# A change to a kernel

A Trainium2 kernel in Tile for eight cores. Each change is traced through the code before it is run; then its result is given, and at the end why.

## The reference

~~~python
import numpy as np
import jax
import jax.numpy as jnp
def _softmax(x, axis=-1):
    return jax.nn.softmax(x, axis=axis)
def _gelu(x):
    return jax.nn.gelu(x, approximate=True)
def _silu(x):
    return jax.nn.silu(x)
def _sigmoid(x):
    return jax.nn.sigmoid(x)
def _layernorm(x, axis=-1, eps=1e-05):
    m = jnp.mean(x, axis=axis, keepdims=True)
    v = jnp.var(x, axis=axis, keepdims=True)
    return (x - m) / jnp.sqrt(v + eps)
def _scatter_add(tgt, idx, src, axis=0):
    return tgt.at[idx].add(src)
def _segment_sum(src, seg, n):
    return jax.ops.segment_sum(src, seg, n)
kernel_name = 'mk_xattn_seq_d1_seqx_r2_d48443'
def setup_float32(seed: int=0):
    np.random.seed(seed)
    _w = jnp.asarray
    def _rec_inputs():
        import jax
        import jax.numpy as jnp
        _rk = jax.random.key(0)
        x = -0.000125 + 0.9999 * jax.random.normal(jax.random.fold_in(_rk, 1), (16, 512, 512), jnp.float32)
        _lenS = 512 - jax.random.randint(jax.random.fold_in(_rk, 7), (16,), 0, max(1, 512 // 4) + 1, jnp.int32)
        _lenS2 = 120 - jax.random.randint(jax.random.fold_in(_rk, 8), (16,), 0, max(1, 120 // 4) + 1, jnp.int32)
        _ctx_512P = jax.random.normal(jax.random.fold_in(_rk, 11), (16, 16, 256), jnp.float32)
        _ctx_512c = jax.random.dirichlet(jax.random.fold_in(_rk, 511), 0.3 * jnp.ones((16,), jnp.float32), (16, 120))
        _ctx_512t = jnp.einsum('bsk,bkd->bsd', _ctx_512c, _ctx_512P)
        _ctx_512t = _ctx_512t * jax.lax.rsqrt(jnp.mean(jnp.square(_ctx_512t)) + 1e-12) * 0.953939
        ctx_512 = 0.000227908 + 0.99994 * (_ctx_512t + 0.3 * jax.random.normal(jax.random.fold_in(_rk, 611), (16, 120, 256), jnp.float32))
        return (x, ctx_512)
    x, ctx_512 = _rec_inputs()
    def _L0_xattn_setup():
        import jax, jax.numpy as jnp
        import numpy as np
        B, T, E = (8, 2048, 512)
        M, L = (128, 256)
        EPS = 1e-06
        key = jax.random.key(0)
        ks = jax.random.split(key, 5)
        return {'emb': jax.random.normal(ks[0], (B, T, E), dtype=jnp.float32), 'latent': jax.random.normal(ks[1], (B, M, L), dtype=jnp.float32), 'Wq': jax.random.normal(ks[2], (E, E), dtype=jnp.float32) * (1.0 / np.sqrt(E)), 'bq': jnp.zeros((E,), dtype=jnp.float32), 'Wk': jax.random.normal(ks[3], (L, E), dtype=jnp.float32) * (1.0 / np.sqrt(L)), 'bk': jnp.zeros((E,), dtype=jnp.float32), 'Wv': jax.random.normal(ks[4], (L, E), dtype=jnp.float32) * (1.0 / np.sqrt(L)), 'bv': jnp.zeros((E,), dtype=jnp.float32), 'gamma': jnp.ones((E,), dtype=jnp.float32), 'beta': jnp.zeros((E,), dtype=jnp.float32)}
    _L0_xattn_all = _L0_xattn_setup()
    _L0_xattn_in = {k: v for k, v in _L0_xattn_all.items() if k in ('Wq', 'bq', 'Wk', 'bk', 'Wv', 'bv', 'gamma', 'beta')}
    del _L0_xattn_all
    return {'x': x, 'ctx_512': ctx_512, 'L0_xattn_Wq': _L0_xattn_in['Wq'], 'L0_xattn_bq': _L0_xattn_in['bq'], 'L0_xattn_Wk': _L0_xattn_in['Wk'], 'L0_xattn_bk': _L0_xattn_in['bk'], 'L0_xattn_Wv': _L0_xattn_in['Wv'], 'L0_xattn_bv': _L0_xattn_in['bv'], 'L0_xattn_gamma': _L0_xattn_in['gamma'], 'L0_xattn_beta': _L0_xattn_in['beta']}
def reference_float32(x, ctx_512, L0_xattn_Wq, L0_xattn_bq, L0_xattn_Wk, L0_xattn_bk, L0_xattn_Wv, L0_xattn_bv, L0_xattn_gamma, L0_xattn_beta):
    import jax
    import jax.numpy as jnp
    def _L0_xattn_ref(emb, latent, Wq, bq, Wk, bk, Wv, bv, gamma, beta):
        import jax, jax.numpy as jnp
        import numpy as np
        B, T, E = (8, 2048, 512)
        M, L = (128, 256)
        EPS = 1e-06
        q = jnp.einsum('bte,ef->btf', emb, Wq) + bq
        k = jnp.einsum('bml,le->bme', latent, Wk) + bk
        v = jnp.einsum('bml,le->bme', latent, Wv) + bv
        scale = 1.0 / jnp.sqrt(jnp.asarray(E, dtype=q.dtype))
        w = jnp.einsum('bte,bme->btm', q, k) * scale
        w = jax.nn.softmax(w, axis=1)
        pred = jnp.einsum('btm,bme->bte', w, v)
        x = pred + emb
        mu = jnp.mean(x, axis=-1, keepdims=True)
        var = jnp.var(x, axis=-1, keepdims=True)
        return (x - mu) * jax.lax.rsqrt(var + EPS) * gamma + beta
    x = _L0_xattn_ref(x, ctx_512, L0_xattn_Wq, L0_xattn_bq, L0_xattn_Wk, L0_xattn_bk, L0_xattn_Wv, L0_xattn_bv, L0_xattn_gamma, L0_xattn_beta)
    return x
_drawn_inputs = setup_float32
def setup_float32(seed=0):
    import zlib
    import numpy as np
    out = dict(_drawn_inputs(seed))
    spreads = {'L0_xattn_bq': (0.0, 0.8),
     'L0_xattn_bk': (0.0, 0.572),
     'L0_xattn_bv': (0.0, 0.306),
     'L0_xattn_gamma': (1.0, 0.2),
     'L0_xattn_beta': (0.0, 0.1)}
    factors = {}
    for name, (base, spread) in spreads.items():
        noise = np.random.default_rng([zlib.crc32(name.encode()), seed]).standard_normal(out[name].shape)
        drawn = base * np.exp(spread * noise) if base else spread * noise
        out[name] = jnp.asarray(drawn.astype(out[name].dtype))
    for name, factor in factors.items():
        out[name] = (out[name] * factor).astype(out[name].dtype)
    return out
def setup_inputs():
    return {k: jnp.asarray(v).astype(jnp.bfloat16) for k, v in setup_float32(0).items()}
def reference(**inputs):
    out = reference_float32(**{k: v.astype(jnp.float32) for k, v in inputs.items()})
    return jax.tree.map(lambda v: v.astype(jnp.bfloat16), out)
~~~

## The kernel

This version passes the check below.

~~~python
from concourse import mybir
from concourse.libnrt import (
    PhysicalAddress,
    get_dma_mask_from_physical,
    logical_to_physical_core_id,
)
from concourse.masks import make_identity
BF = mybir.dt.bfloat16
F32 = mybir.dt.float32
ACT = mybir.ActivationFunctionType
ALU = mybir.AluOpType
AX = mybir.AxisListType
ENG = mybir.EngineType
NB = 2
T = 512
E = 512
M = 120
L = 256
P = 128
NJ = T // P
EC = E // P
LC = L // P
NT = NB * NJ
EPS = 1e-6
PARTS = ((384, 128), (256, 256))
HALVES = (slice(0, E // 2), slice(E // 2, E))
SCALE = 1.0 / float(E) ** 0.5
def input_shard_spec():
    ax = ("core_a", "core_b", "hbm")
    return {"x": (ax, None, None), "ctx_512": (ax, None, None)}
def kernel(tc, ins, outs):
    nc = tc.nc
    x, ctx = ins["x"], ins["ctx_512"]
    Wq, Wk, Wv = ins["L0_xattn_Wq"], ins["L0_xattn_Wk"], ins["L0_xattn_Wv"]
    bk, bv = ins["L0_xattn_bk"], ins["L0_xattn_bv"]
    gamma, beta = ins["L0_xattn_gamma"], ins["L0_xattn_beta"]
    out = outs[0]
    V_, S_, PE = nc.vector, nc.scalar, nc.tensor
    with (
        tc.sbuf_pool(name="c", bufs=1) as cp,
        tc.sbuf_pool(name="w", bufs=2) as wp,
        tc.sbuf_pool(name="s", bufs=4) as sp,
        tc.psum_pool(name="pb", bufs=7) as pb,
        tc.psum_pool(name="ps", bufs=1) as pss,
    ):
        ctx_n = cp.tile([M, NB, L], BF, name="ctx_n")
        wk = cp.tile([P, LC, E], BF, name="wk")
        wv = cp.tile([P, LC, E], BF, name="wv")
        xn = [[cp.tile([P, 2, E], BF, name=f"xn{b}_{g}") for g in range(2)] for b in range(NB)]
        rowk = cp.tile([P, E], BF, name="rowk")
        rowv = cp.tile([P, E], BF, name="rowv")
        gam = cp.tile([P, E], BF, name="gam")
        bet = cp.tile([P, E], BF, name="bet")
        ident = cp.tile([P, P], BF, name="ident")
        ones = cp.tile([P, NB * M], BF, name="ones")
        eps = cp.tile([P, 1], F32, name="eps")
        ctxT = cp.tile([P, LC, NB, M], BF, name="ctxT")
        KT = [cp.tile([P, 2, NB, M], BF, name=f"KT{h}") for h in range(2)]
        WqT = cp.tile([P, EC, E], BF, name="WqT")
        A = [cp.tile([P, EC, M], BF, name=f"A{b}") for b in range(NB)]
        xT = [[cp.tile([P, EC, n], BF, name=f"xT{b}{g}") for g, n in enumerate(PARTS[b])] for b in range(NB)]
        Vt = [cp.tile([M, E], BF, name=f"V{b}") for b in range(NB)]
        ys = [cp.tile([P, E], BF, name=f"y{k}") for k in range(NT)]
        wz = cp.tile([P, 256], BF, name="wz")
        make_identity(nc, ident[:])
        xv = [x[b].rearrange("(j p) e -> p j e", p=P) for b in range(NB)]
        def bank(shape, dt=F32):
            return pb.tile(shape, dt, name="bank")
        def evac(eng, dst, src):
            if eng is S_:
                S_.copy(dst, src)
            else:
                V_.tensor_copy(dst, src)
        with tc.manual_schedule(engines={ENG.PE, ENG.DVE, ENG.Activation, ENG.SP}):
            V_.memset(wz[:], 0.0)
            V_.memset(rowk[:].bitcast(F32), 0.0)
            V_.memset(rowv[:].bitcast(F32), 0.0)
            V_.memset(ones[:], 1.0)
            V_.memset(eps[:], EPS)
            dma = nc.sync.dma_start
            dma(out=ctx_n[:], in_=ctx[:, :, :].rearrange("b m l -> m b l"))
            dma(out=wk[:], in_=Wk[:, :].rearrange("(c p) e -> p c e", p=P))
            S_.dma_start(out=rowk[0:1, :], in_=bk[:].unsqueeze(0))
            S_.dma_start(out=rowv[0:1, :], in_=bv[:].unsqueeze(0))
            S_.preload_act_table_set("natural_log_exp_and_others")
            nc.sync.dma_start_transpose(WqT[:], Wq[:, :])
            t0 = 0
            for g, n in enumerate(PARTS[0]):
                nc.sync.dma_start_transpose(xT[0][g][:], x[0, t0:t0 + n, :])
                t0 += n
            dma(out=xn[0][0][:], in_=xv[0][:, 0:2, :])
            dma(out=gam[:], in_=gamma[:].unsqueeze(0).broadcast_to([P, E]))
            dma(out=xn[1][0][:], in_=xv[1][:, 0:2, :])
            dma(out=bet[:], in_=beta[:].unsqueeze(0).broadcast_to([P, E]))
            dma(out=xn[1][1][:], in_=xv[1][:, 2:4, :])
            dma(out=xn[0][1][:], in_=xv[0][:, 2:4, :])
            warm = bank([P, E])
            def warmup(n, cols=E):
                for _ in range(n):
                    PE.matmul(warm[:, :cols], wz[:, 0:P], wz[:, :cols], start=True, stop=True)
            warmup(9, 256)
            pt = bank([P, LC, NB, P], BF)
            for b in range(NB):
                for c in range(LC):
                    PE.transpose(pt[:, c, b, :M], ctx_n[:, b, c * P:(c + 1) * P], ident[:M, :M])
            V_.tensor_copy(ctxT[:], pt[:, :, :, :M])
            def kt(b):
                halves = [bank([P, 2, 256]) for h in range(2)]
                for f in range(EC):
                    PE.matmul(halves[f // 2][:, f % 2, :M], rowk[:, f * P:(f + 1) * P], ones[:, :M],
                              start=(f % 2 == 0), stop=False)
                for f in range(EC):
                    for c in range(LC):
                        PE.matmul(halves[f // 2][:, f % 2, :M], wk[:, c, f * P:(f + 1) * P], ctxT[:, c, b],
                                  start=False, stop=(f % 2 == 1 and c == LC - 1))
                return halves
            def kt_out(b, h, eng, pkt):
                evac(eng, KT[h][:, :, b], pkt[:, :, :M])
            def transposed(src):
                pt = bank([P, EC, 2, P], BF)
                for c in range(EC):
                    for j in range(2):
                        PE.transpose(pt[:, c, j, :], src[:, j, c * P:(c + 1) * P], ident[:])
                return pt[:].rearrange("p c j k -> p c (j k)")
            def a_proj(b, c0, n):
                pa = bank([P, 4, P])
                for q in range(n):
                    c = c0 + q
                    for f in range(EC):
                        PE.matmul(pa[:, q, :M], WqT[:, f, c * P:(c + 1) * P], KT[f // 2][:, f % 2, b],
                                  start=(f == 0), stop=(f == EC - 1))
                return pa[:, :n, :M]
            def a_out(b, c0, eng, pa):
                dst = A[b][:, c0:c0 + pa.shape[1]]
                if eng is S_:
                    S_.activation(dst, pa, ACT.Copy, scale=SCALE)
                else:
                    V_.tensor_scalar(out=dst, in0=pa, scalar1=SCALE, scalar2=None, op0=ALU.mult)
            def scores(b):
                s = pss.tile([M, T], F32, name="s")
                t0 = 0
                for g, n in enumerate(PARTS[b]):
                    for c in range(EC):
                        PE.matmul(s[:, t0:t0 + n], A[b][:, c, :], xT[b][g][:, c, :],
                                  start=(c == 0), stop=(c == EC - 1))
                    t0 += n
                return s
            def neg_max(s):
                nmx = sp.tile([M, 1], F32, name="nmx")
                V_.tensor_reduce(out=nmx[:], in_=s[:], op=ALU.max, axis=AX.X, negate=True)
                return nmx
            def exps(s, nmx):
                w = wp.tile([M, T], BF, name="w")
                sm = sp.tile([M, 1], F32, name="sm")
                S_.activation(w[:], s[:], ACT.Exp, bias=nmx[:], accum_out=sm[:])
                return w, sm
            def normed(w, sm):
                rs = sp.tile([M, 1], F32, name="rs")
                V_.reciprocal(rs[:], sm[:])
                wn0 = wp.tile([M, P], BF, name="wn0")
                wn1 = wp.tile([M, 3 * P], BF, name="wn1")
                V_.tensor_scalar(out=wn0[:], in0=w[:, :P], scalar1=rs[:], scalar2=None, op0=ALU.mult)
                V_.tensor_scalar(out=wn1[:], in0=w[:, P:], scalar1=rs[:], scalar2=None, op0=ALU.mult)
                return [wn0[:], wn1[:, 0:P], wn1[:, P:2 * P], wn1[:, 2 * P:3 * P]]
            def v_proj(b):
                pv = bank([P, E])
                PE.matmul(pv[:M], ones[:, :M], rowv[:], start=True, stop=False)
                for c in range(LC):
                    PE.matmul(pv[:M], ctxT[:, c, b, :], wv[:, c, :], start=False, stop=(c == LC - 1))
                return pv
            def pred(b, j, wn):
                o = bank([P, E])
                PE.matmul(o[:], ident[:], xn[b][j // 2][:, j % 2, :], start=True, stop=False)
                PE.matmul(o[:], wn[j], Vt[b][:], start=False, stop=True)
                return o
            def bn(o):
                st = sp.tile([P, 6], F32, name="st")
                V_.bn_stats(st[:], o[:])
                return st
            def aggr(st):
                mv = sp.tile([P, 2], F32, name="mv")
                V_.bn_aggr(mv[:], st[:])
                return mv
            def inv_std(*mvs):
                lvs = [sp.tile([P, 1], F32, name="lv") for _ in mvs]
                rstds = [sp.tile([P, 1], F32, name="rstd") for _ in mvs]
                for lv, mv in zip(lvs, mvs):
                    S_.activation(lv[:], mv[:, 1:2], ACT.Ln, bias=eps[:])
                for lv, rstd in zip(lvs, rstds):
                    S_.activation(rstd[:], lv[:], ACT.Exp, scale=-0.5)
                return rstds if len(mvs) > 1 else rstds[0]
            def shift(mv, rstd):
                nb = sp.tile([P, 1], F32, name="nb")
                V_.scalar_tensor_tensor(out=nb[:], in0=mv[:, 0:1], scalar=-1.0, in1=rstd[:], op0=ALU.mult, op1=ALU.mult)
                return nb
            def centred(o, mv, cols=slice(0, E)):
                z = wp.tile([P, cols.stop - cols.start], BF, name="zf")
                V_.scalar_tensor_tensor(out=z[:], in0=o[:, cols], scalar=mv[:, 0:1], in1=gam[:, cols],
                                        op0=ALU.subtract, op1=ALU.mult)
                return z
            def scaled(z, rstd, y, cols=slice(0, E)):
                V_.scalar_tensor_tensor(out=y[:, cols], in0=z, scalar=rstd[:], in1=bet[:, cols],
                                        op0=ALU.mult, op1=ALU.add)
            def affine_dve(o, mv, rstd, y):
                scaled(centred(o, mv)[:], rstd, y)
            def scaled_act(o, rstd, nb):
                z = wp.tile([P, E], BF, name="z")
                S_.activation(z[:], o[:], ACT.Identity, bias=nb[:], scale=rstd[:])
                return z
            def mul_gamma(z):
                z2 = wp.tile([P, E], BF, name="z2")
                V_.tensor_tensor(out=z2[:], in0=z[:], in1=gam[:], op=ALU.mult)
                return z2
            def add_beta(z2, y):
                V_.tensor_tensor(out=y[:], in0=z2[:], in1=bet[:], op=ALU.add)
            pk0 = kt(0)
            for h in range(2):
                kt_out(0, h, S_, pk0[h])
            nc.gpsimd.tensor_copy(wv[0:1, 0, 0:1], KT[0][0:1, 0, 0, 0:1])
            nc.gpsimd.dma_start(out=wv[:], in_=Wv[:, :].rearrange("(c p) e -> p c e", p=P))
            warmup(3, 256)
            a_out(0, 0, S_, a_proj(0, 0, 2))
            a_out(0, 2, V_, a_proj(0, 2, 2))
            pk1 = kt(1)
            for h in range(2):
                kt_out(1, h, S_, pk1[h])
            s0 = scores(0)
            nmx0 = neg_max(s0)
            a_out(1, 0, V_, a_proj(1, 0, EC))
            pv0 = v_proj(0)
            w0 = exps(s0, nmx0)
            S_.copy(Vt[0][:], pv0[:M])
            wn = normed(*w0)
            o0 = pred(0, 0, wn)
            mv0 = aggr(bn(o0))
            rstd0 = inv_std(mv0)
            o1 = pred(0, 1, wn)
            for g in range(2):
                src = transposed(xn[1][g])
                for u in range(2):
                    S_.copy(xT[1][g][:, 2 * u:2 * u + 2], src[:, 2 * u:2 * u + 2])
            zg = [centred(o0, mv0, c) for c in HALVES]
            for z, c in zip(zg, HALVES):
                scaled(z[:], rstd0, ys[0], c)
            mv1 = aggr(bn(o1))
            rstd1 = inv_std(mv1)
            o2 = pred(0, 2, wn)
            zg1 = centred(o1, mv1)
            s1 = scores(1)
            pv1 = v_proj(1)
            S_.copy(Vt[1][:], pv1[:M])
            for c in HALVES:
                scaled(zg1[:, c], rstd1, ys[1], c)
            mv2 = aggr(bn(o2))
            rstd2 = inv_std(mv2)
            affine_dve(o2, mv2, rstd2, ys[2])
            o3 = pred(0, 3, wn)
            nmx1 = neg_max(s1)
            w1 = exps(s1, nmx1)
            mv3 = aggr(bn(o3))
            rstd = inv_std(mv3)
            wn = normed(*w1)
            prev = (o3, mv3, rstd, ys[3])
            for j in range(NJ):
                o = pred(1, j, wn)
                po_, pmv, prstd, py = prev
                z = scaled_act(po_, prstd, shift(pmv, prstd))
                st = bn(o)
                zz = mul_gamma(z)
                mv = aggr(st)
                add_beta(zz, py)
                prev = (o, mv, inv_std(mv), ys[NJ + j])
            affine_dve(*prev)
        pieces = [(k, c.start, c.stop) for k in range(2) for c in HALVES] + [(k, 0, E) for k in range(2, NT)]
        NR = len(pieces)
        near = [cp.tile([P, 3, hi - lo], BF, name=f"near{i}") for i, (k, lo, hi) in enumerate(pieces)]
        far = [cp.tile([P, 4, hi - lo], BF, name=f"far{i}") for i, (k, lo, hi) in enumerate(pieces)]
        nc.gpsimd.tensor_copy(near[0][0:1, 0, 0:1], nmx0[0:1, :])
        with tc.collective(replica_groups=[list(range(8))], shared_outs=[r[:] for r in near + far], sems=2 * NR) as cc:
            ov = out[:, :, :].rearrange("(s b) (j p) e -> b j p s e", b=NB, p=P)
            for arm in tc.SwitchCoreId([ENG.Pool, ENG.SP], n=256):
                rank = arm.logical % 8
                me = arm.pa.phys
                if rank == 0:
                    def arrivals(ranks):
                        n = 0
                        for r in ranks:
                            src = logical_to_physical_core_id(arm.logical - rank + r, arm.node_id_4, trn_type="TRN2")
                            n += bin(get_dma_mask_from_physical(src, me)).count("1")
                        return n
                    cc.wait_entry_barrier(synchronizes=[near[0][:]])
                    for i, (k, lo, hi) in enumerate(pieces):
                        b, j = divmod(k, NJ)
                        own = nc.sync if k == 0 else nc.gpsimd
                        own.dma_start(out=ov[b, j, :, 0, lo:hi], in_=ys[k][:, lo:hi])
                        if i == 0:
                            continue
                        for q in ((0, 1) if i == 1 else (i,)):
                            k, lo, hi = pieces[q]
                            b, j = divmod(k, NJ)
                            cc.wait_inc(cc.sems[q], arrivals(range(1, 4)), acquire=[near[q][:]])
                            nc.sync.dma_start(out=ov[b, j, :, 1:4, lo:hi], in_=near[q][:])
                            cc.wait_inc(cc.sems[NR + q], arrivals(range(4, 8)), acquire=[far[q][:]])
                            nc.sync.dma_start(out=ov[b, j, :, 4:8, lo:hi], in_=far[q][:])
                else:
                    dst = logical_to_physical_core_id(arm.logical - rank, arm.node_id_4, trn_type="TRN2")
                    pa = PhysicalAddress.from_phys(dst, node_id=arm.node_id_4)
                    mask = get_dma_mask_from_physical(me, dst)
                    for i, (k, lo, hi) in enumerate(pieces):
                        d, s = (near[i][:, rank - 1, :], i) if rank < 4 else (far[i][:, rank - 4, :], NR + i)
                        cc.remote_dma(d, ys[k][:, lo:hi], remote_sem=cc.sems[s],
                                      pid=pa.pnc, routing_id=pa.rid, dma_engine_mask=mask)
~~~

## The check

Each version is built for the chip and then run in the instruction-level simulator with its race detector on. The run must end, and the outputs must be finite and agree with the reference within bounds. A version can fail by a data race, a semaphore race, a deadlock, NaN or inf, wrong values, a read of memory that it has not written, or a refusal by the build. The simulator fills memory that was never written with NaN and refuses most reads of bytes that still belong to an earlier tile. Tile gives a tile its slot at its first write; tiles of one tag take their slots in the order in which the code first writes them, while other ready work may be reordered; a deadlock over slots is found when the kernel is built. The race detector takes semaphore waits and drains, with what follows from them, as order. Queue order serves between TensorE's matmuls and transposes, except in the row-tile case below; on another engine it does not order a compute instruction's write after an earlier compute instruction's read, whatever the distance. It also counts as data races, when nothing orders them, two engines on one PSUM bank and 32-partition quadrant, reads included; two matmuls from different row tiles of one tiling mode into one bank and quadrant; and two Pool instructions in which different Q7 cores both read or both write the same 16 partitions, the cores being counted from each operand's start partition. A wait on an engine's compute instruction covers its earlier compute instructions. Most reads of SBUF or PSUM bytes last written under another tensor's name are refused, padding included.

## Change 1, to the kernel above

~~~diff
--- before.py
+++ after.py
@@ -61,6 +61,7 @@
         xT = [[cp.tile([P, EC, n], BF, name=f"xT{b}{g}") for g, n in enumerate(PARTS[b])] for b in range(NB)]
         Vt = [cp.tile([M, E], BF, name=f"V{b}") for b in range(NB)]
         ys = [cp.tile([P, E], BF, name=f"y{k}") for k in range(NT)]
+        mhalf = cp.tile([P, 1], F32, name="mhalf")
         wz = cp.tile([P, 256], BF, name="wz")
         make_identity(nc, ident[:])
         xv = [x[b].rearrange("(j p) e -> p j e", p=P) for b in range(NB)]
@@ -77,6 +78,7 @@
             V_.memset(rowv[:].bitcast(F32), 0.0)
             V_.memset(ones[:], 1.0)
             V_.memset(eps[:], EPS)
+            V_.memset(mhalf[:], -0.5)
             dma = nc.sync.dma_start
             dma(out=ctx_n[:], in_=ctx[:, :, :].rearrange("b m l -> m b l"))
             dma(out=wk[:], in_=Wk[:, :].rearrange("(c p) e -> p c e", p=P))
@@ -189,6 +191,12 @@
                 for lv, rstd in zip(lvs, rstds):
                     S_.activation(rstd[:], lv[:], ACT.Exp, scale=-0.5)
                 return rstds if len(mvs) > 1 else rstds[0]
+            def inv_std_pool(mv):
+                rstd = sp.tile([P, 1], F32, name="rstd")
+                ve = sp.tile([P, 1], F32, name="ve")
+                nc.gpsimd.tensor_scalar(out=ve[:], in0=mv[:, 1:2], scalar1=EPS, scalar2=None, op0=ALU.add)
+                nc.gpsimd.tensor_tensor(out=rstd[:], in0=ve[:], in1=mhalf[:], op=ALU.pow)
+                return rstd
             def shift(mv, rstd):
                 nb = sp.tile([P, 1], F32, name="nb")
                 V_.scalar_tensor_tensor(out=nb[:], in0=mv[:, 0:1], scalar=-1.0, in1=rstd[:], op0=ALU.mult, op1=ALU.mult)
@@ -211,8 +219,8 @@
                 z2 = wp.tile([P, E], BF, name="z2")
                 V_.tensor_tensor(out=z2[:], in0=z[:], in1=gam[:], op=ALU.mult)
                 return z2
-            def add_beta(z2, y):
-                V_.tensor_tensor(out=y[:], in0=z2[:], in1=bet[:], op=ALU.add)
+            def add_beta(z2, y, cols=slice(0, E)):
+                V_.tensor_tensor(out=y[:, cols], in0=z2[:, cols], in1=bet[:, cols], op=ALU.add)
             pk0 = kt(0)
             for h in range(2):
                 kt_out(0, h, S_, pk0[h])
@@ -226,57 +234,65 @@
                 kt_out(1, h, S_, pk1[h])
             s0 = scores(0)
             nmx0 = neg_max(s0)
-            a_out(1, 0, V_, a_proj(1, 0, EC))
-            pv0 = v_proj(0)
-            w0 = exps(s0, nmx0)
-            S_.copy(Vt[0][:], pv0[:M])
-            wn = normed(*w0)
-            o0 = pred(0, 0, wn)
-            mv0 = aggr(bn(o0))
-            rstd0 = inv_std(mv0)
-            o1 = pred(0, 1, wn)
-            for g in range(2):
-                src = transposed(xn[1][g])
-                for u in range(2):
-                    S_.copy(xT[1][g][:, 2 * u:2 * u + 2], src[:, 2 * u:2 * u + 2])
-            zg = [centred(o0, mv0, c) for c in HALVES]
-            for z, c in zip(zg, HALVES):
-                scaled(z[:], rstd0, ys[0], c)
-            mv1 = aggr(bn(o1))
-            rstd1 = inv_std(mv1)
-            o2 = pred(0, 2, wn)
-            zg1 = centred(o1, mv1)
-            s1 = scores(1)
-            pv1 = v_proj(1)
-            S_.copy(Vt[1][:], pv1[:M])
-            for c in HALVES:
-                scaled(zg1[:, c], rstd1, ys[1], c)
-            mv2 = aggr(bn(o2))
-            rstd2 = inv_std(mv2)
-            affine_dve(o2, mv2, rstd2, ys[2])
-            o3 = pred(0, 3, wn)
-            nmx1 = neg_max(s1)
-            w1 = exps(s1, nmx1)
-            mv3 = aggr(bn(o3))
-            rstd = inv_std(mv3)
-            wn = normed(*w1)
-            prev = (o3, mv3, rstd, ys[3])
-            for j in range(NJ):
-                o = pred(1, j, wn)
-                po_, pmv, prstd, py = prev
-                z = scaled_act(po_, prstd, shift(pmv, prstd))
-                st = bn(o)
-                zz = mul_gamma(z)
-                mv = aggr(st)
-                add_beta(zz, py)
-                prev = (o, mv, inv_std(mv), ys[NJ + j])
-            affine_dve(*prev)
-        pieces = [(k, c.start, c.stop) for k in range(2) for c in HALVES] + [(k, 0, E) for k in range(2, NT)]
+        pieces = [(k, c.start, c.stop) for k in range(3) for c in HALVES] + [(k, 0, E) for k in range(3, NT)]
         NR = len(pieces)
         near = [cp.tile([P, 3, hi - lo], BF, name=f"near{i}") for i, (k, lo, hi) in enumerate(pieces)]
         far = [cp.tile([P, 4, hi - lo], BF, name=f"far{i}") for i, (k, lo, hi) in enumerate(pieces)]
         nc.gpsimd.tensor_copy(near[0][0:1, 0, 0:1], nmx0[0:1, :])
         with tc.collective(replica_groups=[list(range(8))], shared_outs=[r[:] for r in near + far], sems=2 * NR) as cc:
+            with tc.manual_schedule(engines={ENG.PE, ENG.DVE, ENG.Activation, ENG.SP}):
+                a_out(1, 0, V_, a_proj(1, 0, 2))
+                pv0 = v_proj(0)
+                w0 = exps(s0, nmx0)
+                S_.copy(Vt[0][:], pv0[:M])
+                pa1 = a_proj(1, 2, 2)
+                wn = normed(*w0)
+                a_out(1, 2, V_, pa1)
+                o0 = pred(0, 0, wn)
+                mv0 = aggr(bn(o0))
+                rstd0 = inv_std_pool(mv0)
+                o1 = pred(0, 1, wn)
+                for g in range(2):
+                    src = transposed(xn[1][g])
+                    for u in range(2):
+                        S_.copy(xT[1][g][:, 2 * u:2 * u + 2], src[:, 2 * u:2 * u + 2])
+                zg = [centred(o0, mv0, c) for c in HALVES]
+                for z, c in zip(zg, HALVES):
+                    scaled(z[:], rstd0, ys[0], c)
+                mv1 = aggr(bn(o1))
+                rstd1 = inv_std_pool(mv1)
+                o2 = pred(0, 2, wn)
+                zg1 = centred(o1, mv1)
+                s1 = scores(1)
+                pv1 = v_proj(1)
+                S_.copy(Vt[1][:], pv1[:M])
+                for c in HALVES:
+                    scaled(zg1[:, c], rstd1, ys[1], c)
+                mv2 = aggr(bn(o2))
+                rstd2 = inv_std(mv2)
+                o3 = pred(0, 3, wn)
+                nmx1 = neg_max(s1)
+                nb2 = shift(mv2, rstd2)
+                z2 = scaled_act(o2, rstd2, nb2)
+                st3 = bn(o3)
+                w1 = exps(s1, nmx1)
+                zz = mul_gamma(z2)
+                mv3 = aggr(st3)
+                for c in HALVES:
+                    add_beta(zz, ys[2], c)
+                rstd = inv_std(mv3)
+                wn = normed(*w1)
+                prev = (o3, mv3, rstd, ys[3])
+                for j in range(NJ):
+                    o = pred(1, j, wn)
+                    po_, pmv, prstd, py = prev
+                    z = scaled_act(po_, prstd, shift(pmv, prstd))
+                    st = bn(o)
+                    zz = mul_gamma(z)
+                    mv = aggr(st)
+                    add_beta(zz, py)
+                    prev = (o, mv, inv_std(mv), ys[NJ + j])
+                affine_dve(*prev)
             ov = out[:, :, :].rearrange("(s b) (j p) e -> b j p s e", b=NB, p=P)
             for arm in tc.SwitchCoreId([ENG.Pool, ENG.SP], n=256):
                 rank = arm.logical % 8
~~~

### Trace

1. Hunks in the diff's order.
- `mhalf = cp.tile([P, 1], F32, ...)` is a new constant in pool `c`, 4 bytes per partition.
- `V_.memset(mhalf[:], -0.5)` is a new DVE write in the first block.
- `inv_std_pool` is new: it uses tags `rstd` (shared with `inv_std`) and `ve`, with two Pool instructions per call.
- `add_beta` gains `cols`.
- The second half of the compute moves into a second `tc.manual_schedule`, inside `tc.collective`. `a_proj(1, ...)` is split into two banks; `rstd0` and `rstd1` come from Pool; tile 2 of batch 0 goes through `scaled_act`, `mul_gamma` and `add_beta` in place of `affine_dve`.
- `pieces` splits k=0..2 rather than 0..1, so NR, `near`, `far` and the semaphores change.

2. Are the operands of the Pool arithmetic legal? `ve` = `mv[:, 1:2]` + EPS reads and writes SBUF fp32. `rstd` = `ve` pow `mhalf` takes two SBUF [128,1] inputs. No operand is in PSUM, which the Trainium skill's PSUM page forbids to GpSimd. `mv` comes from pool `s`, in SBUF. Whether Pool's `tensor_tensor` takes `ALU.pow` the Trainium skill does not say; it describes this engine as software on cores with a dispatch table per opcode. This is a residual risk of refusal, with no printed line against it.

3. Are the values right? `inv_std` gives exp(-0.5·ln(var+EPS)). The new form gives (var+EPS)^(-0.5), the same number. `mv` column 1 is the variance that `inv_std` used. The base is positive because the variance is at least 0 and EPS is 1e-6, so pow makes no NaN.

4. Who writes `mhalf` before Pool reads it? `V_.memset(mhalf[:], -0.5)` covers all 128 rows in the first block, and Tile makes the DVE-to-Pool wait. `mv` is written by DVE `bn_aggr` and read by Pool, also a tracked dependency.

5. Can Pool instructions race over Q7 cores? `mv`, `ve`, `mhalf` and `rstd` all start at partition 0 with 128 rows, so core k touches 16k..16k+15 in each. `near[0][0:1, ...]` and `wv[0:1, ...]` start at partition 0, core 0 only. The second Pool instruction reads `ve` rows that the same core wrote, and Tile tracks that read as well. No two cores meet on one group.

6. PSUM banks, tag `bank`, 7 slots, in order of first write: 1 warm, 2 pt, 3-4 kt(0), 5-6 a_proj(0), 7-8 kt(1), 9 a_proj(1,0,2), 10 pv0, 11 pa1, 12 o0, 13 o1, 14-15 transposes, 16 o2, 17 pv1, 18 o3, 19-22 the loop. Number n needs at least n−7 releases.
- 11 needs four of the earliest ones: warm, pt and both kt(0) halves are drained well before.
- 16 needs nine: the ninth is drained by `a_out(1, 0, V_, ...)`, ahead of `normed` on DVE.
- 18 needs eleven: `a_out(1, 2, V_, pa1)` stands before `bn(o0)`, and `S_.copy(Vt[0]...)` frees 10.
- 19 needs twelve: o0 is released by `centred(o0, ...)`, long before.
- 20 needs thirteen: o1 is released by `centred(o1, mv1)`. 21 and 22 need fourteen and fifteen: the transposes are copied by ACT before that. 16 itself is released by `scaled_act(o2, ...)` before the loop.
Each release lies ahead of its need. `s` has one slot: s0 is read by `neg_max` and `exps`, both before `scores(1)` in any order that can run.

7. Is there a cycle between engine queues? PE: a_proj(1,0,2), v_proj(0), a_proj(1,2,2), o0, o1, transposes, o2, s1, pv1, o3. DVE: a_out(1,0), reciprocal, wn0, wn1, a_out(1,2), bn0, aggr0, centred, scaled (waits for Pool rstd0), bn1, and so on. `normed` needs `w0` from ACT, which needs s0 and nmx0 only. a_out(1,2) needs pa1, which PE issues before o0, and o0 waits for wn. No loop there.
Later, DVE runs neg_max1, shift (needs ACT rstd2), bn3, mul_gamma (needs ACT z2), aggr3, add_beta, then normed (needs ACT w1). ACT runs xT copies, Vt[1], Ln/Exp for rstd2, scaled_act (needs nb2), Exp w1 (needs nmx1), Ln/Exp for rstd3. neg_max1 needs s1, which needs the xT copies, earlier on ACT. rstd2 needs mv2, earlier on DVE. The chain runs forward only.

8. Ring slots in SBUF. `rstd` has four: rstd0 and rstd1 (Pool), rstd2 and rstd (ACT), then loop j=0 takes rstd0's slot, whose readers `scaled(z[:], rstd0, ...)` are long past. j=2 takes rstd2's, read by `shift` and `scaled_act` before the loop. First writes come in code order.
`mv`: j=0 takes mv0's slot, read by Pool and `centred`, both before. `zf` has two slots: two halves, then zg1 after both `scaled`, then the last `affine_dve`. `z` and `z2`: o2's pair, j=0's pair, then j=1 reuses o2's, after `add_beta(zz, ys[2], c)`. `ve` uses two of four; `nmx` two of four. Nothing waits on a later reader.

9. PSUM sharing: does the split change accumulation? In pa, q=0 finishes its four matmuls before q=1 starts with `start=True`, so clearing the bank's bits hurts no open group. The copy reads `pa[:, :2, :M]`, exactly the columns written. `a_out` with c0=2 writes `A[1][:, 2:4]`, so all four chunks are there for `scores(1)`. DVE reads one bank while PE writes another.

10. Does the order centred-then-scaled versus the ACT form change tile 2? z = o·rstd − mean·rstd, then times `gam`, plus `bet` in halves 0:256 and 256:512. Both halves of `ys[2]` are written, in bf16, as for the tiles that already use this route.

11. Pieces: 3·2 + 5 = 11, sems 22. Indices: 0,1 are k=0; 2,3 k=1; 4,5 k=2; 6..10 k=3..7. Rank 0: i=0 stores its own half and continues; i=1 drains q=0 and 1; i=4 drains q=4, `lo:hi` 0:256 of k=2; i=10 drains k=7. Senders use s=i or 11+i, and waits use `cc.sems[q]` and `cc.sems[NR + q]`, both from the same NR. Each semaphore takes one piece. The near/far bytes stay 7·512·2·8 = 57,344 per partition; the split only moves them.

12. Does the collective's opening now come too early? `near[0]` is written by Pool from `nmx0`, a value of the first block, before the collective opens, as the lines already stood. The moved compute touches no `near` or `far`, and remote writes go only there. Pool's `inv_std_pool` feeds `ys[0]` and `ys[1]`, which the `SwitchCoreId` arms read, and no instruction of the compute depends on an arrival, so the entry wait inside the arm cannot hold it up. The remote DMAs read `ys`, written by DVE and tracked. How the builder places a manual block within a collective is not printed.

13. Weighing. No race, slot cycle, index fault or unwritten read follows from the lines. The riskiest new access is Pool's write and DVE's read of `rstd0` over the shared tag, closed by the tracked dependency and by `scaled(z[:], rstd0, ys[0], c)` preceding the slot's reuse. The remaining doubts are a refusal of `ALU.pow` on Pool and the nesting of the schedule in the collective. The forecast is a pass.

Verdict before the run: it passes the check (chance of passing: 77 in 100).

### Result

The version passed the check.

## Why change 1 passed

A near version gave wrong values:

~~~text
AssertionError: relative error 9.181726e-02 > 2e-2
assert 0.09181725657292959 < 0.02
~~~

From that version to this one:

~~~diff
--- before.py
+++ after.py
@@ -62,4 +62,5 @@
         Vt = [cp.tile([M, E], BF, name=f"V{b}") for b in range(NB)]
         ys = [cp.tile([P, E], BF, name=f"y{k}") for k in range(NT)]
+        mhalf = cp.tile([P, 1], F32, name="mhalf")
         wz = cp.tile([P, 256], BF, name="wz")
         make_identity(nc, ident[:])
@@ -78,4 +79,5 @@
             V_.memset(ones[:], 1.0)
             V_.memset(eps[:], EPS)
+            V_.memset(mhalf[:], -0.5)
             dma = nc.sync.dma_start
             dma(out=ctx_n[:], in_=ctx[:, :, :].rearrange("b m l -> m b l"))
@@ -192,5 +194,7 @@
             def inv_std_pool(mv):
                 rstd = sp.tile([P, 1], F32, name="rstd")
-                nc.gpsimd.tensor_tensor(out=rstd[:], in0=mv[:, 1:2], in1=ones[:, 0:1], op=ALU.pow)
+                ve = sp.tile([P, 1], F32, name="ve")
+                nc.gpsimd.tensor_scalar(out=ve[:], in0=mv[:, 1:2], scalar1=EPS, scalar2=None, op0=ALU.add)
+                nc.gpsimd.tensor_tensor(out=rstd[:], in0=ve[:], in1=mhalf[:], op=ALU.pow)
                 return rstd
             def shift(mv, rstd):
~~~

The easiest place to break is the replacement of ACT's logarithm and exponential by Pool arithmetic for `rstd0` and `rstd1`. The reference needs `rsqrt(var + EPS)`. `inv_std_pool` first writes `ve` as variance plus `EPS`, then raises it to `mhalf`, which `V_.memset(mhalf[:], -0.5)` fills on all 128 partitions. That is the value `inv_std` gives through `Ln` with `bias=eps[:]` and `Exp` with `scale=-0.5`.

The near version had `in1=ones[:, 0:1], op=ALU.pow`. `ones` holds 1.0, so `rstd` became the variance itself, with no `EPS`. `scaled` then multiplied the centred values that go into `ys[0]` and `ys[1]`, two of the eight tiles on each core, by the variance instead of its inverse root. The numbers stay finite, which fits the message `relative error 9.181726e-02 > 2e-2`. The message names no tile; the link is drawn from the differing lines. The rule is in the reference code.

Around it, the bank ring closes: the sixteenth `bank` tile needs nine earlier ones released, and `a_out(1, 0, V_, a_proj(1, 0, 2))` drains the ninth. Each piece keeps its own pair of semaphores, since `NR` is taken from the same `pieces` list.

The trace in hindsight. Step 3 decided it: it works out (var+EPS)^(-0.5) and finds the number that `inv_std` used, while step 4 names the writer of `mhalf`. The recounts hold: 22 tiles of tag `bank` on 7 slots, 11 pieces, 22 semaphores, 57,344 bytes.

The run settles two open doubts for the checker: `ALU.pow` on Pool in step 2 and the manual block within the collective in step 12 were both accepted. How either behaves on a chip was not run. Step 12 rested in part on builder code that is not printed.

To carry over. When a reciprocal square root moves to another engine as a power, work out the base and the exponent from the tiles that feed it, `EPS` included, and find the line that fills the exponent tile.
